# A change to a kernel

A Trainium2 kernel in Tile for eight cores. Each change is traced through the code before it is run; then its result is given, and at the end why.

## The inputs

From the reference program:

~~~python
kernel_name = 'mk_sandwich_d1_jaxref_r8_7b3f67'
_drawn_inputs = setup_float32
def setup_float32(seed: int=0):
    np.random.seed(seed)
    _w = jnp.asarray
    def _L0_attn_setup():
        import jax, jax.numpy as jnp
        import numpy as np
        B, S, D, H, HD = (2, 256, 128, 16, 64)
        key = jax.random.key(0)
        ks = jax.random.split(key, 5)
        sc = 1.0 / np.sqrt(D)
        return {'x': jax.random.normal(ks[0], (B, S, D), jnp.float32), 'Wq': jax.random.normal(ks[1], (D, H, HD), jnp.float32) * sc, 'bq': jnp.zeros((H, HD), jnp.float32), 'Wk': jax.random.normal(ks[2], (D, H, HD), jnp.float32) * sc, 'bk': jnp.zeros((H, HD), jnp.float32), 'Wv': jax.random.normal(ks[3], (D, H, HD), jnp.float32) * sc, 'bv': jnp.zeros((H, HD), jnp.float32), 'Wo': jax.random.normal(ks[4], (H, HD, D), jnp.float32) * (1.0 / np.sqrt(H * HD)), 'bo': jnp.zeros((D,), jnp.float32)}
    _L0_attn_in = _L0_attn_setup()
    def _L0_ffn_setup():
        import jax, jax.numpy as jnp
        import numpy as np
        D_MODEL, D_FF, RANK = (128, 512, 32)
        B, S = (4, 512)
        key = jax.random.key(0)
        ks = jax.random.split(key, 7)
        return {'x': jax.random.normal(ks[0], (B, S, D_MODEL), dtype=jnp.float32), 'U1': jax.random.normal(ks[1], (D_MODEL, RANK), dtype=jnp.float32) * 0.02, 'V1': jax.random.normal(ks[2], (RANK, D_FF), dtype=jnp.float32) * 0.02, 'b1': jnp.zeros((D_FF,), dtype=jnp.float32), 'U2': jax.random.normal(ks[3], (D_FF, RANK), dtype=jnp.float32) * 0.02, 'V2': jax.random.normal(ks[4], (RANK, D_MODEL), dtype=jnp.float32) * 0.02, 'b2': jnp.zeros((D_MODEL,), dtype=jnp.float32)}
    _L0_ffn_in = _L0_ffn_setup()
    _d = {'L0_attn_x': _L0_attn_in['x'], 'L0_attn_Wq': _L0_attn_in['Wq'], 'L0_attn_bq': _L0_attn_in['bq'], 'L0_attn_Wk': _L0_attn_in['Wk'], 'L0_attn_bk': _L0_attn_in['bk'], 'L0_attn_Wv': _L0_attn_in['Wv'], 'L0_attn_bv': _L0_attn_in['bv'], 'L0_attn_Wo': _L0_attn_in['Wo'], 'L0_attn_bo': _L0_attn_in['bo'], 'L0_ffn_U1': _L0_ffn_in['U1'], 'L0_ffn_V1': _L0_ffn_in['V1'], 'L0_ffn_b1': _L0_ffn_in['b1'], 'L0_ffn_U2': _L0_ffn_in['U2'], 'L0_ffn_V2': _L0_ffn_in['V2'], 'L0_ffn_b2': _L0_ffn_in['b2']}
    _x0 = _d['L0_attn_x']
    _d['L0_attn_x'] = jax.random.normal(jax.random.fold_in(jax.random.key(0), 1), (2, 2048, 128), dtype=_x0.dtype)
    del _x0
    return _d
def setup_float32(seed=0):
    import zlib
    import numpy as np
    out = dict(_drawn_inputs(seed))
    spreads = {'L0_attn_bq': (0.0, 0.269),
     'L0_attn_bk': (0.0, 0.8),
     'L0_attn_bv': (0.0, 0.1),
     'L0_attn_bo': (0.0, 0.1),
     'L0_ffn_b1': (0.0, 0.408),
     'L0_ffn_b2': (0.0, 0.1)}
    factors = {'L0_ffn_U1': 8.0, 'L0_ffn_V1': 8.0, 'L0_ffn_U2': 3.36, 'L0_ffn_V2': 2.795}
    for name, (base, spread) in spreads.items():
        noise = np.random.default_rng([zlib.crc32(name.encode()), seed]).standard_normal(out[name].shape)
        drawn = base * np.exp(spread * noise) if base else spread * noise
        out[name] = jnp.asarray(drawn.astype(out[name].dtype))
    for name, factor in factors.items():
        out[name] = (out[name] * factor).astype(out[name].dtype)
    return out
def setup_inputs():
    return {k: jnp.asarray(v).astype(jnp.bfloat16) for k, v in setup_float32(0).items()}
~~~

## The kernel

This version passes the check below. Parts that the changes do not touch are left out, as marked.

~~~python
import concourse.bass as bass
import concourse.tile as tile
from concourse import mybir
from concourse.masks import make_identity
F32 = mybir.dt.float32
BF16 = mybir.dt.bfloat16
I32 = mybir.dt.int32
OP = mybir.AluOpType
AF = mybir.ActivationFunctionType
AX = mybir.AxisListType
EPS = 1e-5
NB, S, D, H, HD, FF = 2, 2048, 128, 16, 64, 512
QB = 512
NT = S // QB
KT = S // 128
NCH = NB * NT
NF = NCH // 2
WPACK = 3 * 128 + 16
DEN_MAX = 1e28
def input_shard_spec():
    heads = ("core_a", "core_b", "hbm")
    return {
        "L0_attn_Wq": (None, heads, None),
        "L0_attn_Wk": (None, heads, None),
        "L0_attn_Wv": (None, heads, None),
        "L0_attn_bq": (heads, None),
        "L0_attn_bk": (heads, None),
        "L0_attn_bv": (heads, None),
    }
class Kernel:
    def __init__(self, tc, ins, out):
        self.tc, self.nc, self.ins, self.out = tc, tc.nc, ins, out
    def build(self):
        tc = self.tc
        with (
            tc.sbuf_pool(name="consts", bufs=1) as self.const,
            tc.sbuf_pool(name="acts", bufs=1) as self.acts,
            tc.sbuf_pool(name="work", bufs=2) as self.work,
            tc.sbuf_pool(name="small", bufs=3) as self.small,
            tc.psum_pool(name="ps_s", bufs=2) as self.ps_s,
            tc.psum_pool(name="ps_acc", bufs=1) as self.ps_acc,
            tc.psum_pool(name="ps_m", bufs=2) as self.ps_m,
        ):
            with (
                tc.sbuf_pool(name="pp", bufs=24) as self.pp,
                tc.sbuf_pool(name="tree", bufs=14) as self.tree,
                tc.manual_schedule(),
            ):
                self.attention()
            with tc.sbuf_pool(name="exact", bufs=1) as self.acts:
                self.fallback()
    def load_x(self, eng, b, g):
        t = self.const.tile([128, 4, D], BF16, name=f"xg{b}_{g}")
        eng.dma_start(
            out=t[:], in_=self.ins["L0_attn_x"][b, g * QB : (g + 1) * QB, :].rearrange("(p n) d -> p n d", n=4)
        )
        self.xg[b, g] = t
    def load_first(self):
        nc, const, ins = self.nc, self.const, self.ins
        self.xg, self.w, self.bqk = {}, {}, {}
        def weight(eng, nm):
            wt = const.tile([128, 128], BF16, name=f"w{nm}")
            eng.dma_start(out=wt[:], in_=ins["L0_attn_W" + nm].rearrange("d h k -> d (h k)"))
            self.w[nm] = wt
        def bias(eng, nm):
            bt = const.tile([128, 1], BF16, name=f"b{nm}")
            eng.dma_start(out=bt[:], in_=ins["L0_attn_b" + nm].rearrange("h (k o) -> (h k) o", o=1))
            self.bqk[nm] = bt
# ... lines 69 to 76 left out
        self.bvb = const.tile([128, 128], BF16, name="bvb")
# ... lines 78 to 83 left out
        self.rows = const.tile([1, 128 + 128 + 512], BF16, name="rows")
# ... lines 85 to 87 left out
    def first_consts(self):
        nc, const = self.nc, self.const
        self.ident = const.tile([128, 128], BF16, name="ident")
        make_identity(nc, self.ident[:])
        self.nhalf = const.tile([128, 16], F32, name="nhalf")
        nc.gpsimd.memset(self.nhalf[:], -0.5)
        self.epsc = const.tile([128, 1], F32, name="epsc")
        nc.gpsimd.memset(self.epsc[:], EPS)
        self.ones = const.tile([1, 128], BF16, name="ones")
        nc.gpsimd.memset(self.ones[:], 1.0)
        self.onec = const.tile([128, 1], BF16, name="onec")
        nc.gpsimd.memset(self.onec[:], 1.0)
    def load_late(self):
        nc, const, ins = self.nc, self.const, self.ins
        q = nc.sync
        self.wo0 = const.tile([128, 8, D], BF16, name="wo0")
        q.dma_start(out=self.wo0[:], in_=ins["L0_attn_Wo"].rearrange("(r h) k m -> (h k) r m", h=2))
        q.dma_start(out=self.bo, in_=ins["L0_attn_bo"].rearrange("(o k) -> o k", o=1))
        q.dma_start(out=self.b2, in_=ins["L0_ffn_b2"].rearrange("(o k) -> o k", o=1))
        q.dma_start(out=self.b1, in_=ins["L0_ffn_b1"].rearrange("(o k) -> o k", o=1))
        self.b1c = const.tile([128, 4], BF16, name="b1c")
        q.dma_start(out=self.b1c[:], in_=ins["L0_ffn_b1"].rearrange("(f p) -> p f", p=128))
        self.u1 = const.tile([128, 32], BF16, name="u1")
        q.dma_start(out=self.u1[:], in_=ins["L0_ffn_U1"][:, :])
        self.v1 = const.tile([32, FF], BF16, name="v1")
        q.dma_start(out=self.v1[:], in_=ins["L0_ffn_V1"][:, :])
        self.u2 = const.tile([128, 4, 32], BF16, name="u2")
        q.dma_start(out=self.u2[:], in_=ins["L0_ffn_U2"].rearrange("(f p) r -> p f r", p=128))
        self.v20 = const.tile([32, D], BF16, name="v20")
        q.dma_start(out=self.v20[:], in_=ins["L0_ffn_V2"][:, :])
        pid = q.partition_id()
        xr = ins["L0_attn_x"].rearrange("b (t p s) d -> (b t) s p d", s=8, p=64)
        self.xo = const.tile([128, NF, D], BF16, name="xo")
        for ch in range(NCH):
            f, cc = divmod(ch, 2)
            q.dma_start(
                out=self.xo[cc * 64 : cc * 64 + 64, f, :],
                in_=xr[ch, bass.ds(pid, 1), :, :].rearrange("s p d -> (s p) d"),
            )
    UNIT = 0.93
    def grab(self):
        me = object()
        self.waitq.append(me)
        while not self.free_at or self.waitq[0] is not me or min(self.free_at) > self.now + 0.6:
            yield
        self.waitq.pop(0)
        self.free_at.remove(min(self.free_at))
    def pe(self, cost, ready=0.0):
        while ready > self.now + 0.6 or self.pe_used + cost > self.pe_room:
            yield
        self.pe_used += cost
        return self.now + 0.8 + self.pe_used
    def tick(self, n=1.0):
        self.now += n * self.UNIT
        self.turn = not self.turn
        self.pe_used, self.pe_room = 0.0, 0.58 if self.turn else 0.0
    def dv(self, cost, ready=0.0):
        while ready > max(self.qv, self.now) + 0.6 or self.qv > self.now + 1.3:
            yield
        self.qv = max(self.qv, self.now, ready) + cost
        return self.qv + 0.1
    def po(self, cost, ready=0.0):
        while ready > max(self.qg, self.now) + 0.3 or self.qg > self.now + 2.5:
            yield
        self.qg = max(self.qg, self.now, ready) + cost
        return self.qg + 0.1
    def until(self, ready):
        while ready > self.now:
            yield
    def drop(self):
        self.free_at.append(self.qv + 0.1)
    def mm_tile(self, shape, dtype, name):
        return self.ps_m.tile(shape, dtype, name=name, tag="m")
    def centred(self, src, shape, name):
        nc, const = self.nc, self.const
        dst = const.tile(shape, BF16, name=name)
        n = shape[1] if len(shape) == 3 else 1
        m = const.tile([shape[0], n, 1], F32, name=name + "m")
        s3 = src if len(shape) == 3 else src.unsqueeze(1)
        d3 = dst[:] if len(shape) == 3 else dst[:].unsqueeze(1)
        nc.vector.tensor_reduce(out=m[:, :, 0], in_=s3, op=OP.add, axis=AX.X)
        nc.vector.scalar_tensor_tensor(
            d3, m[:].broadcast_to([shape[0], n, D]), -1.0 / D, s3, OP.mult, OP.add
        )
        return dst
    def prep_weights(self):
        nc, const = self.nc, self.const
        yield from self.dv(2.5)
        self.wo = self.centred(self.wo0[:], [128, 8, D], "wo")
        yield
        yield from self.dv(1.8)
        self.v2 = self.centred(self.v20[:], [32, D], "v2")
        self.bo_c = self.centred(self.bo, [1, D], "boc")
        self.b2_c = self.centred(self.b2, [1, D], "b2c")
        yield from self.grab()
        t = yield from self.pe(0.28)
        ps = self.mm_tile([32, 5, 128], BF16, "pt")
        nc.tensor.transpose(ps[:, 0, :], self.u1[:], self.ident[:])
        for f in range(4):
            nc.tensor.transpose(ps[:, 1 + f, :], self.u2[:, f, :], self.ident[:])
        ut = const.tile([32, 5, 128], BF16, name="ut")
        t = yield from self.dv(0.65, t)
        nc.vector.tensor_copy(ut[:], ps[:])
        self.drop()
        yield from self.grab()
        t1 = yield from self.pe(0.28, t)
        self.w1 = const.tile([128, FF], BF16, name="w1")
        ps = self.mm_tile([128, FF], F32, "pw1")
        nc.tensor.matmul(ps[:], lhsT=ut[:, 0, :], rhs=self.v1[:], start=True, stop=True)
        yield from self.dv(0.65, t1)
        nc.vector.tensor_copy(self.w1[:], ps[:])
        self.drop()
        yield from self.grab()
        t = yield from self.pe(0.28, t)
        self.w2 = const.tile([128, 4, D], BF16, name="w2")
        ps = self.mm_tile([128, 4, D], F32, "pw2")
        for f in range(4):
            nc.tensor.matmul(ps[:, f, :], lhsT=ut[:, 1 + f, :], rhs=self.v2[:], start=True, stop=True)
        yield from self.dv(1.3, t)
        nc.vector.tensor_copy(self.w2[:], ps[:])
        self.w2h = const.tile([128, 4, D], BF16, name="w2h")
        nc.vector.tensor_scalar(self.w2h[:], ps[:], 0.5, None, OP.mult)
        self.drop()
    def norm_stats(self, srcs, parts, tag):
        nc, sm, v = self.nc, self.small, self.nc.vector
        n = len(srcs)
        st = sm.tile([128, n, 6], F32, name="st", tag="st" + tag)
        mv = sm.tile([128, n, 2], F32, name="mv", tag="mv" + tag)
        r = sm.tile([128, 2, n], F32, name="rs", tag="rs" + tag)
# ... lines 217 to 221 left out
        nc.gpsimd.tensor_tensor(r[:parts, 1, :], r[:parts, 0, :], self.nhalf[:parts, :n], OP.pow)
        return mv[:parts, :, 0], r[:parts, 1, :]
    def neg_shift(self, mean, r, tag):
        nb = self.small.tile([128, 4], F32, name="nb", tag="nb" + tag)
        n = mean.shape[-1]
        self.nc.vector.scalar_tensor_tensor(nb[:, :n], mean, -1.0, r, OP.mult, OP.mult)
        return nb
    def stats_only(self, b, g, ns, st):
        if st is None:
            st = self.small.tile([128, 4, 6], F32, name="st", tag="stx")
        for n in ns:
            self.nc.vector.bn_stats(st[:, n, :], self.xg[b, g][:, n, :])
        return st
    def stats_close(self, b, g, st):
        v = self.nc.vector
        mv = self.small.tile([128, 4, 2], F32, name="mv", tag="mvx")
        r = self.small.tile([128, 2, 4], F32, name="rs", tag="rsx")
        for n in range(4):
            v.bn_aggr(mv[:, n, :], st[:, n, :])
        v.tensor_scalar(r[:, 0, :], mv[:, :, 1], EPS, None, OP.add)
        self.nc.gpsimd.tensor_tensor(r[:, 1, :], r[:, 0, :], self.nhalf[:, :4], OP.pow)
        self.st[b, g] = mv[:, :, 0], r[:, 1, :]
    def stats4(self, b, g):
        st = self.stats_only(b, g, range(4), None)
        mv = self.small.tile([128, 4, 2], F32, name="mv", tag="mvx")
        for n in range(4):
            self.nc.vector.bn_aggr(mv[:, n, :], st[:, n, :])
        return mv
    def group_stats(self, b, g):
        xg = self.xg[b, g]
        self.st[b, g] = self.norm_stats([xg[:, n, :] for n in range(4)], 128, "x")
    def group_nb(self, b, g):
        self.nb[b, g] = self.neg_shift(*self.st[b, g], "x")
    def group_norm(self, b, g, eng, eng2=None):
        r, nb = self.st[b, g][1], self.nb[b, g]
        xn = self.work.tile([128, 4, D], BF16, name="xn", tag="xn", bufs=4)
        for n in range(4):
            (eng2 if eng2 and n < 2 else eng).tensor_scalar(
                xn[:, n, :], self.xg[b, g][:, n, :], r[:, n : n + 1], nb[:, n : n + 1], OP.mult, OP.add
            )
        self.xn[b, g] = xn
    def group_T(self, b, g):
        ps = self.mm_tile([128, 4, 128], BF16, "pxT")
        for n in range(4):
            self.nc.tensor.transpose(ps[:, n, :], self.xn[b, g][:, n, :], self.ident[:])
        return ps
    def group_T_evac(self, b, g, ps):
        dst = self.xnT[b][:, g * QB : (g + 1) * QB].rearrange("d (p n) -> d n p", n=4)
        self.nc.vector.tensor_copy(dst, ps[:])
    def proj_qk(self, b, g, nm):
        ps = self.mm_tile([128, QB], F32, "pqk")
        self.nc.tensor.matmul(
            ps[:], lhsT=self.w[nm][:], rhs=self.xnT[b][:, g * QB : (g + 1) * QB], start=True, stop=True
        )
        return ps
    def proj_qk_evac(self, b, g, nm, ps, on_act=False):
        dst = (self.qT if nm == "q" else self.kT)[b, g]
        self.ready.add((nm, b, g))
        if on_act:
            self.nc.scalar.activation(dst[:], ps[:], AF.Identity, bias=self.bqk[nm][:], scale=1.0)
        else:
            self.nc.vector.tensor_scalar(dst[:], ps[:], self.bqk[nm][:], None, OP.add)
    def proj_v(self, b, g):
        nc = self.nc
        ps = self.mm_tile([128, 4, 128], F32, "pv")
        for n in range(4):
            k = g * 4 + n
            nc.tensor.matmul(
                ps[:, n, :], lhsT=self.xnT[b][:, k * 128 : (k + 1) * 128], rhs=self.w["v"][:], start=True, stop=True
            )
        return ps
    def proj_v_evac(self, b, g, ps):
        self.nc.vector.tensor_tensor(
            self.vv[b, g][:], ps[:], self.bvb[:].unsqueeze(1).broadcast_to([128, 4, 128]), OP.add
        )
        self.ready.add(("v", b, g))
    def group(self, b, g, q_too=True):
        t = 2.4 if (b, g) == (0, 1) else 0.0
        if (b, g) not in self.st:
            t = yield from self.dv(1.35)
            self.group_stats(b, g)
            self.qg = max(self.qg, self.now, t) + 1.0
            t = self.qg + 0.1
        if (b, g) not in self.xn:
            t = yield from self.dv(0.1, t)
            self.group_nb(b, g)
            t = yield from self.po(1.7, t)
            self.group_norm(b, g, self.nc.gpsimd)
        yield from self.grab()
        t = yield from self.pe(0.28, t)
        ps = self.group_T(b, g)
        t = yield from self.dv(0.62, t)
        self.group_T_evac(b, g, ps)
        self.drop()
        yield from self.grab()
        tk = yield from self.pe(0.28, t)
        ps = self.proj_qk(b, g, "k")
        yield from self.dv(0.66, tk)
        self.proj_qk_evac(b, g, "k", ps)
        self.drop()
        yield from self.grab()
        tv = yield from self.pe(0.28, t)
        ps = self.proj_v(b, g)
        yield from self.dv(0.66, tv)
        self.proj_v_evac(b, g, ps)
        self.drop()
        if q_too:
            yield from self.group_q(b, g)
    def group_q(self, b, g):
        yield from self.grab()
        t = yield from self.pe(0.28)
        ps = self.proj_qk(b, g, "q")
        yield from self.dv(0.66, t)
        self.proj_qk_evac(b, g, "q", ps)
        self.drop()
    def qk_mm(self, s, ch, j, h, m):
        b, t = divmod(ch, NT)
# ... lines 339 to 341 left out
        self.nc.tensor.matmul(
            s[64 * m : 64 * m + 64, h, :],
            lhsT=k[hs, c0 : c0 + 64],
            rhs=self.qT[b, t][hs, :],
            start=True,
            stop=True,
            tile_position=(64 * h, 64 * m),
        )
    def av_mm(self, acc, ch, j, p, h, m):
        v = self.vv[ch // NT, j // 4]
        ms = slice(64 * m, 64 * m + 64)
        hs = slice(64 * h, 64 * h + 64)
        self.nc.tensor.matmul(
            acc[m][hs, :],
            lhsT=v[ms, j % 4, hs],
            rhs=p[ms, h, :],
            start=(j == 0),
            stop=(j == KT - (2 if ch == NCH - 1 and m == 0 else 1)),
            tile_position=(64 * m, 64 * h),
        )
    def av_last(self, acc, ch, j, p):
        v = self.vv[ch // NT, j // 4]
        for h in range(2):
            hs = slice(64 * h, 64 * h + 64)
            self.nc.tensor.matmul(
                acc[1][hs, :], lhsT=v[:, j % 4, hs], rhs=p[:, h, :], start=False, stop=True, tile_position=(0, 64 * h)
            )
    def av(self, acc, ch, j, p):
        for h in range(2):
            for m in range(2):
                self.av_mm(acc, ch, j, p, h, m)
    def den_mm(self, den, leaves, k):
        t, h = divmod(k, 2)
        n = len(leaves)
        for i, lf in enumerate(leaves):
            self.nc.tensor.matmul(
                den[:, k : k + 1],
                lhsT=lf[:, h, t * 128 : t * 128 + 128],
                rhs=self.onec[:],
                start=i == 0,
                stop=i == n - 1,
            )
    def scale_rows(self, ch, den):
        nc = self.nc
        rd = self.small.tile([128, 8], BF16, name="rd", tag="rd")
        with nc.allow_low_precision("softmax denominators feed a bf16 product"):
            nc.vector.reciprocal(rd[:], den[:])
        nc.vector.tensor_tensor(self.dens[:, ch, :], rd[:], den[:], OP.max)
        return rd
    def spread(self, rd):
        rb = self.mm_tile([128, 4, 128], F32, "rb")
        self.spread_to(rb, rd)
        return rb
    def spread_to(self, rb, rd):
        for k in range(8):
            t, h = divmod(k, 2)
            self.nc.tensor.matmul(
                rb[64 * h : 64 * h + 64, t, :],
                lhsT=rd[:, k : k + 1].broadcast_to([128, 64]),
                rhs=self.ident[:],
                start=True,
                stop=True,
                tile_position=(0, 64 * h),
            )
    def finish(self, ch, o, t_o):
        u0 = self.u
        while len(self.leaves[ch]) < 5:
            yield
        u1 = self.u
        yield from self.grab()
        den = self.mm_tile([128, 8], F32, "den")
        for t in range(4):
            for k in (2 * t, 2 * t + 1):
                e = yield from self.pe(0.14, self.leaf_at[ch])
                self.den_mm(den, self.leaves[ch], k)
        e = yield from self.dv(0.12, e)
        rd = self.scale_rows(ch, den)
        self.drop()
        yield from self.grab()
        e = yield from self.pe(0.28, e)
        rb = self.spread(rd)
        e = yield from self.dv(0.65, max(e, t_o))
        ot = self.scaled(rb, o)
        self.drop()
        yield from self.po(0.1, e)
        self.exchange(ch, ot)
        print("FIN", ch, u0, u1, self.u, round(self.now, 1), round(self.qv, 1), round(self.qg, 1))
        if ch % 2 == 1:
            yield from self.ffn(ch // 2, e + 2.5)
    def exchange(self, ch, ot):
        f, cc = divmod(ch, 2)
        sem = self.cc.sems[ch]
        self.cc.remote_dma_broadcast_einops(
            self.recv[f][:, :, cc * 64 : cc * 64 + 64], ot[:], remote_sem=sem, rearrange="R q S c -> S q R c"
        )
        self.cc.wait_inc(sem, 16, acquire=[self.recv[f][:, :, cc * 64 : cc * 64 + 64]])
    def rows_stats(self, src, ready):
        t = yield from self.dv(0.55, ready)
        res = self.norm_stats([src], 128, "f")
        self.qg = max(self.qg, self.now, t) + 0.55
        return res, self.qg + 0.1
    def ffn(self, f, t):
        nc = self.nc
# ... lines 445 to 449 left out
        y = self.mm_tile([n, D], F32, "y")
        nc.tensor.matmul(y[:], lhsT=self.ones[:, :n], rhs=self.bo_c[:], start=True, stop=False)
        for c in range(8):
            nc.tensor.matmul(y[:], lhsT=recv[:, c, :], rhs=self.wo[:, c, :], start=False, stop=(c == 7))
            if c == 3:
                t = yield from self.pe(0.3)
        (_, rs), t = yield from self.rows_stats(y[:], t)
        x1 = self.work.tile([128, D], F32, name="x1", tag="x1")
# ... lines 458 to 461 left out
        xn = self.work.tile([128, D], BF16, name="xn2", tag="xn2")
# ... lines 463 to 468 left out
        xnT = self.work.tile([128, n], BF16, name="xn2T", tag="xn2T")
# ... lines 470 to 474 left out
        for k in range(4):
            t1 = yield from self.pe(0.08, t)
            nc.tensor.matmul(u[:, k, :], lhsT=self.w1[:, k * 128 : k * 128 + 128], rhs=xnT[:], start=True, stop=True)
        uh = self.work.tile([128, 4, n], F32, name="uh", tag="uh")
        t = yield from self.dv(0.62, t1)
# ... lines 480 to 482 left out
        z = self.work.tile([128, 4, n], F32, name="z", tag="z")
# ... lines 484 to 488 left out
        nc.scalar.activation(z[:], z[:], AF.Tanh)
        self.now += 0.52
        gl = self.work.tile([128, 4, n], BF16, name="gl", tag="gl")
        t = yield from self.dv(0.62, self.now + 0.1)
        v.scalar_tensor_tensor(gl[:], z[:], 1.0, uh[:], OP.add, OP.mult)
        yield from self.grab()
        t = yield from self.pe(0.28, t)
        fp = self.mm_tile([n, D], F32, "fp")
        nc.tensor.matmul(fp[:], lhsT=self.ones[:, :n], rhs=self.b2_c[:], start=True, stop=False)
        for k in range(4):
            nc.tensor.matmul(fp[:], lhsT=gl[:, k, :], rhs=self.w2h[:, k, :], start=False, stop=(k == 3))
        (_, rs), t = yield from self.rows_stats(fp[:], t)
        fin = self.work.tile([128, D], BF16, name="fin", tag="fin")
        t = yield from self.dv(0.27, t)
        v.scalar_tensor_tensor(fin[:], fp[:], rs, x1[:], OP.mult, OP.add)
        self.drop()
        yield from self.po(0.1, t)
        self.gather(f, fin)
        print("FFN", f, self.u)
        yield from self.until(t + 3)
        self.store(f, nc.scalar if self.u == NCH * KT - 1 else nc.sync)
    def gather(self, f, fin):
        sem = self.cc.sems[NCH + f]
        self.cc.remote_dma_broadcast_einops(self.every[f][:], fin[:], remote_sem=sem, repeat="R p f -> S p R f")
        self.cc.wait_inc(sem, 16, acquire=[self.every[f][:]])
    def store(self, f, eng):
        b, t = divmod(2 * f, NT)
        eng.dma_start(
            out=self.out[b, t * QB : (t + 2) * QB, :].rearrange("(p s) d -> p s d", s=8), in_=self.every[f][:]
        )
    def scaled(self, rb, o):
        ot = self.work.tile([128, 8, 64], BF16, name="ot", tag="ot")
        self.nc.vector.tensor_tensor(
            ot[:].rearrange("p s c -> p c s"),
            rb[:, :, :].rearrange("p t (c s) -> p (t c) s", s=8),
            o[:].rearrange("p (c s) -> p c s", s=8),
            OP.mult,
        )
        return ot
    def heat(self, n):
        for _ in range(n):
            self.nc.tensor.matmul(self.hot, lhsT=self.warm[:, 0:128], rhs=self.warm[:], start=True, stop=True)
    def early_den(self):
        yield from self.grab()
        self.tden = self.mm_tile([128, 8], F32, "tden")[:, :]
        ch = NCH - 1
        for k in range(5):
            while len(self.leaves[ch]) <= k:
                yield
            yield from self.pe(0.2, self.leaf_at[ch])
            self.tail_den([self.leaves[ch][k]], first=(k == 0))
            self.tden_done = k + 1
    def tail_den(self, leaves, first=False, last=False):
        for i, lf in enumerate(leaves):
            for k in range(8):
                t, h = divmod(k, 2)
                self.nc.tensor.matmul(
                    self.tden[:, k : k + 1],
                    lhsT=lf[:, h, t * 128 : t * 128 + 128],
                    rhs=self.onec[:],
                    start=first and i == 0 and k == 0,
                    stop=last and i == len(leaves) - 1 and k == 7,
                )
    def background(self, tasks, t):
        while self.now < t:
            self.now += 0.3
            self.pe_used, self.pe_room = 0.0, 0.4
            self.step(tasks)
    def tail_stats(self, src):
        sm, v = self.small, self.nc.vector
        st = sm.tile([128, 1, 6], F32, name="st", tag="stf")
        mv = sm.tile([128, 1, 2], F32, name="mv", tag="mvf")
        r = sm.tile([128, 1], F32, name="rst", tag="rst")
        v.bn_stats(st[:, 0, :], src)
        v.bn_aggr(mv[:, 0, :], st[:, 0, :])
        self.nc.scalar.activation(r[:], mv[:, :, 1], AF.Sqrt, bias=self.epsc[:], scale=1.0)
        rr = sm.tile([128, 1], F32, name="rsr", tag="rsr")
        v.reciprocal(rr[:], r[:])
        return mv[:, :, 0], rr[:]
    def tail(self, acc, tasks):
        nc = self.nc
        v, g, te = nc.vector, nc.gpsimd, nc.tensor
        f, n = NF - 1, 128
        s0 = self.s0
        s1 = self.ps_s.tile([128, 2, QB], F32, name="s", tag="s")
        y, u = s0[:, 0, 0:128], s0[:, 1, :].rearrange("p (k n) -> p k n", k=4)
        fp, rb, self.hot = y, s1[:, 0, :].rearrange("p (t c) -> p t c", t=4), s1[:, 1, :]
        t0 = self.now + self.UNIT
        rd = self.small.tile([128, 8], BF16, name="rd", tag="rd")
        with nc.allow_low_precision("softmax denominators feed a bf16 product"):
            v.reciprocal(rd[:], self.tden)
        o = self.work.tile([128, QB], F32, name="o", tag="o")
        v.tensor_tensor(o[:], acc[1][:], self.a0[:], OP.add)
        self.spread_to(rb, rd)
        ot = self.scaled(rb, o)
        self.exchange(NCH - 1, ot)
        v.tensor_tensor(self.dens[:, NCH - 1, :], rd[:], self.tden, OP.max)
        te.matmul(y, lhsT=self.ones[:, :n], rhs=self.bo_c[:], start=True, stop=False)
        for k in range(4):
            te.matmul(
                u[:, k, :], lhsT=self.b1[:, k * 128 : k * 128 + 128], rhs=self.ones[:, :n], start=(k == 0), stop=False
            )
        self.heat(3)
        self.send_flags()
        self.qv = max(self.qv, t0 + 2.8)
        self.background(tasks, t0 + 3.0)
        nc.scalar.preload_act_table(AF.Sqrt)
        recv = self.recv[f]
        for c in range(8):
            te.matmul(y, lhsT=recv[:, c, :], rhs=self.wo[:, c, :], start=False, stop=(c == 7))
        _, rs = self.tail_stats(y)
        self.heat(3)
        x1 = self.work.tile([128, D], F32, name="x1", tag="x1")
# ... lines 602 to 605 left out
        xn = self.work.tile([128, D], BF16, name="xn2", tag="xn2")
# ... lines 607 to 609 left out
        xnT = self.work.tile([128, n], BF16, name="xn2T", tag="xn2T")
        v.tensor_copy(xnT[:], pt[:])
        for k in range(4):
            te.matmul(
                u[:, k, :], lhsT=self.w1[:, k * 128 : k * 128 + 128], rhs=xnT[:], start=False, stop=(k == 3)
            )
        te.matmul(fp, lhsT=self.ones[:, :n], rhs=self.b2_c[:], start=True, stop=False)
        self.background(tasks, t0 + 12.0)
        self.heat(1)
        gl = self.work.tile([128, 4, n], BF16, name="gl", tag="gl")
        nc.scalar.activation(gl[:], u, AF.Gelu_apprx_tanh)
        nc.scalar.preload_act_table(AF.Sqrt)
        for k in range(4):
            te.matmul(fp, lhsT=gl[:, k, :], rhs=self.w2[:, k, :], start=False, stop=(k == 3))
        _, rs = self.tail_stats(fp)
        fin = self.work.tile([128, D], BF16, name="fin", tag="fin")
        v.scalar_tensor_tensor(fin[:], fp, rs, x1[:], OP.mult, OP.add)
        self.gather(f, fin)
        while tasks:
            self.background(tasks, self.now + 0.1)
        self.store(f, nc.sync)
        self.count_flags()
    def send_weights(self):
        nc = self.nc
        self.bvc = self.const.tile([128, 1], BF16, name="bvc")
        nc.sync.dma_start(out=self.bvc[:], in_=self.ins["L0_attn_bv"].rearrange("h (k o) -> (h k) o", o=1))
        pack = self.const.tile([128, WPACK], BF16, name="pack")
        nc.gpsimd.memset(pack[:, 384:], 0.0)
# ... lines 638 to 644 left out
    def send_flags(self):
        nc = self.nc
        v = nc.vector
        ok = self.small.tile([128, NCH * 8], BF16, name="ok")
        v.tensor_scalar(ok[:], self.dens[:].rearrange("p c k -> p (c k)"), DEN_MAX, None, OP.is_le)
        okm = self.small.tile([128, 1], F32, name="okm")
        v.tensor_reduce(out=okm[:], in_=ok[:], op=OP.min, axis=AX.X)
        okw = self.small.tile([128, 16], BF16, name="okw")
        v.tensor_copy(okw[:], okm[:].broadcast_to([128, 16]))
        sem = self.cc.sems[NCH + NF + 1]
        self.cc.remote_dma_broadcast_einops(self.flags_all[:], okw[:], remote_sem=sem, repeat="R p f -> S p R f")
        self.cc.wait_inc(sem, 16, acquire=[self.flags_all[:]])
    def count_flags(self):
        nc = self.nc
        m = self.small.tile([128, 1], F32, name="okr")
        nc.vector.tensor_reduce(out=m[:], in_=self.flags_all[:], op=OP.min, axis=AX.XY)
        mb = self.small.tile([128, 1], BF16, name="okb")
        nc.vector.tensor_copy(mb[:], m[:])
        ps = self.mm_tile([1, 1], F32, "cnt")
        nc.tensor.matmul(ps[:], lhsT=mb[:], rhs=self.onec[:], start=True, stop=True)
        self.count = self.const.tile([1, 1], I32, name="count")
        nc.vector.tensor_copy(self.count[:], ps[:])
    def fallback(self):
        nc, tc = self.nc, self.tc
        good = nc.values_load(self.count[:], min_val=0, max_val=128)
        with tc.If(good < 128):
            self.exact()
    def exact(self):
        nc, tc, a = self.nc, self.tc, self.acts
        v, act, te = nc.vector, nc.scalar, nc.tensor
        xs = a.tile([128, S], BF16, name="xs")
        ws = a.tile([128, WPACK], BF16, name="ws")
        bias = a.tile([128, 4], F32, name="biasf")
        wos = a.tile([128, D], BF16, name="wos")
        qT = a.tile([128, S], BF16, name="qTe")
        kT = a.tile([128, S], BF16, name="kTe")
        vt = a.tile([128, KT, 128], BF16, name="vte")
        yacc = a.tile([128, NB * KT, D], F32, name="yacc")
        qz = [a.tile([128, 128], BF16, name=f"qz{h}") for h in range(2)]
        pe = a.tile([128, S], BF16, name="pex")
        pT = a.tile([128, KT, 128], BF16, name="pTe")
        oT = a.tile([128, 128], BF16, name="oTe")
        sml = a.tile([128, 8], F32, name="smle")
# ... lines 688 to 690 left out
        with tc.For_i(0, NB * 8, 1) as it:
# ... lines 692 to 696 left out
            for g in range(NT):
                for i, dst in enumerate((qT, kT)):
                    ps = self.mm_tile([128, QB], F32, "pe")
                    te.matmul(
                        ps[:], lhsT=ws[:, i * 128 : i * 128 + 128], rhs=xs[:, g * QB : (g + 1) * QB], start=True, stop=True
                    )
                    v.tensor_scalar(dst[:, g * QB : (g + 1) * QB], ps[:], bias[:, i : i + 1], None, OP.add)
                ps = self.mm_tile([128, 4, 128], F32, "pe")
                for n in range(4):
                    k = g * 4 + n
                    te.matmul(
                        ps[:, n, :], lhsT=xs[:, k * 128 : k * 128 + 128], rhs=ws[:, 256:384], start=True, stop=True
                    )
                v.tensor_copy(vt[:, g * 4 : g * 4 + 4, :], ps[:])
            with tc.For_i(0, KT, 1) as qt:
                for h in range(2):
                    hs = slice(64 * h, 64 * h + 64)
                    v.tensor_copy(qz[h][hs, :], qT[hs, bass.ds(qt * 128, 128)])
                    sc = [self.ps_s.tile([128, 2, QB], F32, name="s", tag="s") for _ in range(2)]
                    for g in range(NT):
                        te.matmul(
                            sc[g // 2][:, g % 2, :], lhsT=qz[h][:], rhs=kT[:, g * QB : (g + 1) * QB], start=True, stop=True
                        )
                    for i in range(2):
# ... lines 721 to 745 left out
                ps = self.mm_tile([128, D], F32, "pe")
                te.matmul(ps[:], lhsT=oT[:], rhs=wos[:], start=True, stop=True)
                row = yacc[:].rearrange("p t d -> p (t d)")[:, bass.ds((b * KT + qt) * D, D)]
                v.tensor_tensor(row, row, ps[:], OP.add)
        x_rows = self.ins["L0_attn_x"].rearrange("b s d -> (b s) d")
        out_rows = self.out.rearrange("b s d -> (b s) d")
        xt = a.tile([128, D], BF16, name="xte")
        yt = a.tile([128, D], F32, name="yte")
        x1 = a.tile([128, D], F32, name="x1e")
        xn = a.tile([128, D], BF16, name="xne")
        xnT = a.tile([128, D], BF16, name="xnTe")
        gl = a.tile([128, 4, 128], BF16, name="gle")
        fin = a.tile([128, D], BF16, name="fine")
        with tc.For_i(0, NB * KT, 1) as it:
            nc.sync.dma_start(out=xt[:], in_=x_rows[bass.ds(it * 128, 128), :])
            ps = self.mm_tile([128, D], F32, "pe")
            te.matmul(ps[:], lhsT=self.ones[:], rhs=self.bo_c[:], start=True, stop=True)
            v.tensor_tensor(yt[:], yacc[:].rearrange("p t d -> p (t d)")[:, bass.ds(it * D, D)], ps[:], OP.add)
            _, rs = self.norm_stats([yt[:]], 128, "f")
# ... lines 765 to 771 left out
            for k in range(4):
                ks = slice(k * 128, k * 128 + 128)
                te.matmul(ps[:, k, :], lhsT=self.b1[:, ks], rhs=self.ones[:], start=True, stop=False)
                te.matmul(ps[:, k, :], lhsT=self.w1[:, ks], rhs=xnT[:], start=False, stop=True)
            act.activation(gl[:], ps[:], AF.Gelu_apprx_tanh)
            ps = self.mm_tile([128, D], F32, "pe")
            te.matmul(ps[:], lhsT=self.ones[:], rhs=self.b2_c[:], start=True, stop=False)
            for k in range(4):
                te.matmul(ps[:], lhsT=gl[:, k, :], rhs=self.w2[:, k, :], start=False, stop=(k == 3))
            _, rs = self.norm_stats([ps[:]], 128, "f")
            v.scalar_tensor_tensor(fin[:], ps[:], rs, x1[:], OP.mult, OP.add)
            nc.sync.dma_start(out=out_rows[bass.ds(it * 128, 128), :], in_=fin[:])
    def attention(self):
        nc, tc, a = self.nc, self.tc, self.acts
        self.nb, self.st, self.xn, self.xnT, self.qT, self.kT, self.vv = {}, {}, {}, {}, {}, {}, {}
        self.xnT_all = a.tile([128, NB * S], BF16, name="xnT")
        self.w_all = a.tile([128, 8, WPACK], BF16, name="w_all")
        self.flags_all = a.tile([128, 8, 16], BF16, name="flags_all")
        self.dens = a.tile([128, NCH, 8], F32, name="dens")
        for b in range(NB):
            self.xnT[b] = self.xnT_all[:, b * S : (b + 1) * S]
            for g in range(NT):
                self.qT[b, g] = a.tile([128, QB], BF16, name=f"qT{b}_{g}")
                self.kT[b, g] = a.tile([128, QB], BF16, name=f"kT{b}_{g}")
                self.vv[b, g] = a.tile([128, 4, 128], BF16, name=f"v{b}_{g}")
        self.recv = [a.tile([128, 8, 128], BF16, name=f"recv{f}") for f in range(NF)]
        self.every = [a.tile([128, 8, D], BF16, name=f"every{f}") for f in range(NF)]
        self.waitq = []
        self.free_at = [0.0, 0.0]
        self.now, self.qv, self.qg = 0.0, 0.0, 0.0
        self.pe_used, self.pe_room, self.turn = 0.0, 0.0, False
        self.ready = set()
        self.load_first()
        self.first_consts()
        shared = [t[:] for t in self.recv + self.every + [self.w_all, self.flags_all]]
        with tc.collective(replica_groups=[list(range(8))], shared_outs=shared, sems=NCH + NF + 2) as self.cc:
            self.main_loop()
    def main_loop(self):
        nc = self.nc
        units = [(ch, j) for ch in range(NCH) for j in range(KT)]
        NU = len(units)
# ... lines 813 to 817 left out
        self.warm = self.const.tile([128, QB], BF16, name="warm")
        v.memset(self.warm[:], 0.0)
        wps = self.ps_acc.tile([128, QB], F32, name="acc0")
# ... lines 821 to 826 left out
        xn = self.work.tile([128, 4, D], BF16, name="xn", tag="xn", bufs=4)
        ps = self.mm_tile([128, 4, 128], BF16, "pxT")
        dst = self.xnT[0][:, 0:QB].rearrange("d (p n) -> d n p", n=4)
        for n in (0, 2, 1, 3):
            if n < 2:
                v.tensor_scalar(xn[:, n, :], self.xg[0, 0][:, n, :], r[:, n : n + 1], nb[:, n : n + 1], OP.mult, OP.add)
            else:
                act.activation(
                    xn[:, n, :], self.xg[0, 0][:, n, :], AF.Identity, bias=nb[:, n : n + 1], scale=r[:, n : n + 1]
# ... lines 836 to 845 left out
        v.tensor_scalar(kd[:, 0:256], pk[:, 0:256], self.bqk["k"][:], None, OP.add)
        self.proj_qk_evac(0, 0, "q", pq, on_act=True)
        v.tensor_scalar(kd[:, 256:512], pk[:, 256:512], self.bqk["k"][:], None, OP.add)
        self.ready.add(("k", 0, 0))
        self.heat(2)
        ss = {}
        for u in range(2):
            ss[u] = self.ps_s.tile([128, 2, QB], F32, name="s", tag="s")
# ... lines 854 to 860 left out
        self.group_T_evac(0, 1, px1)
        self.now, self.qv, self.qg = -self.UNIT, 2.0, 0.9
        hold = {}
        def dve(c):
            self.qv = max(self.qv, self.now + 0.9) + c
        def h_nb(g):
            self.group_nb(0, g)
            self.group_norm(0, g, nc.gpsimd)
            self.qg = max(self.qg, self.now) + 1.8
        def h_k(g):
            self.proj_qk_evac(0, g, "k", self.proj_qk(0, g, "k"))
            hold[g] = self.proj_v(0, g)
            dve(0.66)
        def h_v(g):
            self.proj_v_evac(0, g, hold[g])
            dve(0.6)
        def h_T(g):
            self.group_T_evac(0, g, self.group_T(0, g))
            dve(0.6)
        def h_s(g):
            self.group_stats(0, g)
            dve(1.2)
            self.qg = max(self.qg, self.qv) + 1.0
        hooks = {
            1: [(h_nb, 2)],
# ... lines 886 to 889 left out
            6: [(h_v, 2)],
            8: [(h_T, 3)],
            9: [(h_k, 3)],
            10: [(h_v, 3)],
            15: [(lambda _: self.send_weights(), 0)],
        }
        self.load_late()
        tasks = []
        starts = {}
        def at(u, gen):
            starts.setdefault(u, []).append(gen)
        at(11, self.group_q(0, 1))
        at(18, self.group_q(0, 2))
        at(30, self.group_q(0, 3))
        at(14, self.prep_weights())
        self.early = self.early_den()
        at(119, self.early)
        self.tden, self.tden_done = None, 0
        for g in range(4):
            at(24 + 8 * g, self.group(1, g))
        l1q, l2q = [], []
        nodes1 = {}
        def leaf(ch, t, ready):
            self.leaves[ch].append(t)
            self.leaf_at[ch] = max(self.leaf_at.get(ch, 0), ready)
        def tree_add(ch, i, p0, p1):
            t = self.tree.tile([128, 2, QB], BF16, name="t1", tag="t1", bufs=11)
            nc.vector.tensor_tensor(t[:], p0[:], p1[:], OP.add)
            self.qv = max(self.qv, self.now) + 0.61
            if ch == NCH - 1 and i >= 4:
                leaf(ch, t, self.qv + 0.1)
            elif i in (0, 2, 4):
                nodes1[ch, i] = t
            elif i in (1, 3, 5):
                l2q.append((self.qv + 0.1, ch, nodes1.pop((ch, i - 1)), t))
            else:
                leaf(ch, t, self.qv + 0.1)
        def tree_step(force=False):
            while l1q and (self.qv < self.now + 0.8 or len(l1q) > (8 if self.u < 20 else 3) or force):
                tree_add(*l1q.pop(0))
            while l2q and ((l2q[0][0] < max(self.qg, self.now) and self.qg < self.now + 0.7) or force):
                r, ch, t0, t1 = l2q.pop(0)
                t = self.tree.tile([128, 2, QB], BF16, name="t2", tag="t2", bufs=12)
                nc.gpsimd.tensor_tensor(t[:], t0[:], t1[:], OP.add)
                self.qg = max(self.qg, self.now, r) + 2.1
                leaf(ch, t, self.qg + 0.1)
        acc, prev, todo = None, None, []
        for u, (ch, j) in enumerate(units):
            self.u = u
            self.tick()
            if u >= NU - 2:
                self.pe_room = 0.6
            for fn, g in hooks.pop(u, []):
                fn(g)
            tasks[:0] = starts.pop(u, []) if u > 100 else []
            tasks += starts.pop(u, [])
            self.step(tasks)
            need = [("v", ch // NT, j // 4)]
            if u + 2 < NU:
                c2, j2 = units[u + 2]
                need += [("k", c2 // NT, j2 // 4), ("q", c2 // NT, c2 % NT)]
            while not self.ready.issuperset(need):
                self.late.append((u, [x for x in need if x not in self.ready]))
                self.tick(0.2)
                self.pe_room = 0.58
                self.step(tasks)
            if j == 0:
                last_acc = acc
                acc = [self.ps_acc.tile([128, QB], F32, name=f"acc{m}") for m in range(2)]
            p = self.pp.tile([128, 2, QB], BF16, name="p", tag="p")
            nc.scalar.activation(p[:], ss.pop(u)[:], AF.Exp, scale=0.125)
            nxt = None
            if u + 2 < NU:
                nxt = ss[u + 2] = self.ps_s.tile([128, 2, QB], F32, name="s", tag="s")
# ... lines 964 to 966 left out
            if u == NU - 1:
                self.av(*todo.pop(0))
                tree_step(True)
                print("LATE", self.late, "left", len(tasks))
                self.s0 = self.ps_s.tile([128, 2, QB], F32, name="s", tag="s")
                tasks = [t for t in tasks if t is not self.early]
                if self.tden is None:
                    self.tden = self.mm_tile([128, 8], F32, "tden")[:, :]
                self.tail_den(self.leaves[ch][self.tden_done :] + [prev], first=self.tden_done == 0)
                self.a0 = self.work.tile([128, QB], F32, name="a0", tag="a0")
                nc.vector.tensor_copy(self.a0[:], acc[0][:])
                self.qv = max(self.qv, self.now + 0.5) + 0.65
                self.tail_den([p], last=True)
                self.av_last(acc, ch, j, p)
                break
            todo.append((acc, ch, j, p))
            while len(todo) > 1 and (j != 1 or ch == 0):
                self.av(*todo.pop(0))
            if ch == NCH - 1 and j >= 14:
                pass
            elif j % 2 == 1:
                l1q.append((ch, j // 2, prev, p))
            prev = p
            if j == 0 and ch > 0:
                acc0 = last_acc
                a0 = self.work.tile([128, QB], F32, name="a0", tag="a0")
                nc.vector.tensor_copy(a0[:], acc0[0][:])
                o = self.work.tile([128, QB], F32, name="o", tag="o")
                nc.vector.tensor_tensor(o[:], acc0[1][:], a0[:], OP.add)
                self.qv = max(self.qv, self.now + self.UNIT + 0.6) + 1.25
                tasks.insert(0, self.finish(ch - 1, o, self.qv + 0.1))
            tree_step()
        self.tail(acc, tasks)
    def step(self, tasks):
        for gen in list(tasks):
            try:
                next(gen)
            except StopIteration:
                tasks.remove(gen)
def kernel(tc, ins, outs):
    Kernel(tc, ins, outs[0]).build()
~~~

## The check

Each version is built for the chip and then run in the instruction-level simulator with its race detector on. The run must end, and the outputs must be finite and agree with the reference within bounds. A version can fail by a data race, a semaphore race, a deadlock, NaN or inf, wrong values, a read of memory that it has not written, or a refusal by the build. The simulator fills memory that was never written with NaN and refuses most reads of bytes that still belong to an earlier tile. Tile gives a tile its slot at its first write; tiles of one tag take their slots in the order in which the code first writes them, while other ready work may be reordered; a deadlock over slots is found when the kernel is built. The race detector takes semaphore waits and drains, with what follows from them, as order. Queue order serves between TensorE's matmuls and transposes, except in the row-tile case below; on another engine it does not order a compute instruction's write after an earlier compute instruction's read, whatever the distance. It also counts as data races, when nothing orders them, two engines on one PSUM bank and 32-partition quadrant, reads included; two matmuls from different row tiles of one tiling mode into one bank and quadrant; and two Pool instructions in which different Q7 cores both read or both write the same 16 partitions, the cores being counted from each operand's start partition. A wait on an engine's compute instruction covers its earlier compute instructions. Most reads of SBUF or PSUM bytes last written under another tensor's name are refused, padding included.

## Change 1, to the kernel above

~~~diff
--- before.py
+++ after.py
@@ -140,7 +140,7 @@
     def tick(self, n=1.0):
         self.now += n * self.UNIT
         self.turn = not self.turn
-        self.pe_used, self.pe_room = 0.0, 0.58 if self.turn else 0.0
+        self.pe_used, self.pe_room = 0.0, 0.6 if self.turn else 0.0
     def dv(self, cost, ready=0.0):
         while ready > max(self.qv, self.now) + 0.6 or self.qv > self.now + 1.3:
             yield
@@ -506,6 +506,8 @@
         self.gather(f, fin)
         print("FFN", f, self.u)
         yield from self.until(t + 3)
+        while self.hold:
+            yield
         self.store(f, nc.scalar if self.u == NCH * KT - 1 else nc.sync)
     def gather(self, f, fin):
         sem = self.cc.sems[NCH + f]
@@ -573,7 +575,7 @@
         s1 = self.ps_s.tile([128, 2, QB], F32, name="s", tag="s")
         y, u = s0[:, 0, 0:128], s0[:, 1, :].rearrange("p (k n) -> p k n", k=4)
         fp, rb, self.hot = y, s1[:, 0, :].rearrange("p (t c) -> p t c", t=4), s1[:, 1, :]
-        t0 = self.now + self.UNIT
+        t0, self.hold = self.now + self.UNIT, True
         rd = self.small.tile([128, 8], BF16, name="rd", tag="rd")
         with nc.allow_low_precision("softmax denominators feed a bf16 product"):
             v.reciprocal(rd[:], self.tden)
@@ -625,6 +627,7 @@
         fin = self.work.tile([128, D], BF16, name="fin", tag="fin")
         v.scalar_tensor_tensor(fin[:], fp, rs, x1[:], OP.mult, OP.add)
         self.gather(f, fin)
+        self.hold = False
         while tasks:
             self.background(tasks, self.now + 0.1)
         self.store(f, nc.sync)
@@ -796,7 +799,7 @@
                 self.vv[b, g] = a.tile([128, 4, 128], BF16, name=f"v{b}_{g}")
         self.recv = [a.tile([128, 8, 128], BF16, name=f"recv{f}") for f in range(NF)]
         self.every = [a.tile([128, 8, D], BF16, name=f"every{f}") for f in range(NF)]
-        self.waitq = []
+        self.waitq, self.hold = [], False
         self.free_at = [0.0, 0.0]
         self.now, self.qv, self.qg = 0.0, 0.0, 0.0
         self.pe_used, self.pe_room, self.turn = 0.0, 0.0, False
@@ -906,7 +909,7 @@
         at(119, self.early)
         self.tden, self.tden_done = None, 0
         for g in range(4):
-            at(24 + 8 * g, self.group(1, g))
+            at(20 + 7 * g, self.group(1, g))
         l1q, l2q = [], []
         nodes1 = {}
         def leaf(ch, t, ready):
@@ -951,7 +954,7 @@
             while not self.ready.issuperset(need):
                 self.late.append((u, [x for x in need if x not in self.ready]))
                 self.tick(0.2)
-                self.pe_room = 0.58
+                self.pe_room = 0.6
                 self.step(tasks)
             if j == 0:
                 last_acc = acc
~~~

### Trace

1. The hunks in order.
 - `tick`: the PE budget on alternate ticks goes from 0.58 to 0.6. It shifts when generators emit matmuls. No buffer is named.
 - `ffn`: a `while self.hold: yield` goes before `self.store(f, ...)`. It touches the DMA that reads `every[f]`.
 - `tail`: `self.hold = True` at entry, and False after `self.gather(f, fin)`.
 - `attention`: `self.hold` starts False.
 - `main_loop`: `group(1, g)` starts at 20, 27, 34, 41 instead of 24, 32, 40, 48. It moves uses of tags `stx`, `mvx`, `rsx`, `nbx`, `xn`, `m`, and writes of `xnT_all`, `kT`, `vv`, `qT` for batch 1.
 - the late loop: `pe_room` 0.6.

2. Budget arithmetic. `pe` yields while `self.pe_used + cost > self.pe_room`. Two costs of 0.28 give 0.56, and four of 0.14 give 0.56, both accepted before and after. 0.28 with 0.3 makes 0.58, which in floating point may sit just above the old limit and is now accepted. Two of 0.3 now fit as well. Three of 0.2 give 0.6000000000000001, still refused. The largest single cost, 0.4, fits either limit, so no task starves. The effect is a slightly denser PE order.

3. Does a denser PE order break an accumulation? `ffn` opens `y` with `start=True` and may yield at `c == 3`, with other PE work in between. Each `mm_tile` result owns whole banks in `ps_m`, and the Trainium skill's PSUM page states that a `first_mm` clears bits only in its own 2 KiB bank and written quadrants. Work interleaved there goes to other tiles, so `y` keeps its partial sum. `den_mm` finishes its whole leaf loop for one column before yielding, so a later column's start does not hurt it.

4. The `hold` flag as a possible endless loop. It is initialised in `attention` before `main_loop`, so every read finds it. Inside `tail`, `background(tasks, t0 + 3.0)` adds 0.3 to `self.now` each trip whatever the tasks do, so it ends; the call for `t0 + 12.0` likewise. `self.hold = False` precedes `while tasks:`, the only loop that needs the tasks to finish. A held `ffn` thus resumes on the first trip. The flag cannot hang the build.

5. What does a held `ffn` still own? The lines before are `v.scalar_tensor_tensor(fin[:], ...)`, `self.drop()`, the `po` wait, `self.gather(f, fin)` and `until`. Its `fp` slot is already returned, so no `m` grab is blocked by the hold. It is not in `waitq`. `fin` was read by the issued gather.

6. The moved store. Which f can it be? `finish` runs `ffn` for ch 1, 3, 5, so f = 0, 1, 2; ch 7 goes through `tail`. `finish(5)` enters at u = 96, so only f = 2 can reach the tail. Its read is `self.every[2][:]`, filled by `gather(2, fin)`, which carried `wait_inc(sem, 16, acquire=[self.every[f][:]])` with `sems[NCH + 2]`. The last `gather` writes `every[3]` with `sems[NCH + 3]`. Different buffer, different semaphore. The output rows differ too: f = 2 writes `out[1, 0:1024]` and f = 3 writes `out[1, 1024:2048]`. Issuing the store later removes no wait; it still follows its own acquire, and it remains inside the collective scope. `self.u` is 127 there, so it sits on the scalar queue, after the tail's activations.

7. Earlier groups: are inputs produced? `group(1, 0)` at u = 20 reads `xg[1, 0]`, a const tile written by `load_x`; the calls for batch 1 lie in omitted lines. Every DMA of `load_first` is issued before `main_loop`, and the DMA wait comes from Tile's tracking. `ident`, `w["k"]`, `w["v"]` and `bvb` were already used by batch 0. Destinations are named per (b, g), or a separate 512-column slice of `xnT_all`, so no batch 0 reader shares them.

8. Slots of `xn`, four buffers. Batch 0 takes four in order; `group(1, 0)` takes the first again. Its old reader is the transpose of group (0, 0), before the unit loop. (1, 3) reuses that of (0, 3), whose `h_T` is hook 8. From u = 20 on all these readers are already emitted.

9. Small tags, three buffers. `rsx` and `nbx` of (1, 0) are last read by `group_norm(1, 0)`. A fourth allocation before that needs (1, 3)'s statistics at u >= 41, 21 units or about 19.5 time units later. The gates between are only DVE and Pool backlog, around 1.3 and 2.5 units. Order of allocation within the tags stays (1, 0), (1, 1), (1, 2), (1, 3).

10. PSUM slots of tag `m`, two buffers. Between `grab` and `drop` each task in the printed chain holds one, and `waitq` is first come, first served. `group` never holds two: transpose, evacuation, drop, then k, drop, v, drop. With `prep_weights` (u = 14), `group_q(0, 2)` (u = 18) and `finish(0)` (u = 16) there are now four contenders near u = 20. Each in turn evacuates and returns its slot, so the queue moves. `drop` appends a time but follows the emitted evacuation, so the program order has reader before the next writer.

11. Does the crowding make an operand late? q(0, 2) is needed at u = 30 and q(0, 3) at u = 46. If late, `while not self.ready.issuperset(need)` ticks and steps until it is ready, so `qk_mm` is never emitted before its operands. k(1, 0) is needed near u = 62, well after a start at 20.

12. Tree pools under the new Pool load. A t1 write needing a release by an add emitted later would be a slot deadlock if that add waits for the write or for work behind it. Per group the Pool model charges 1.0 + 1.7 = 2.7 in 7 x 0.93 = 6.5; per chunk the t2 adds charge 3 x 2.1 = 6.3 in 14.9. Together about 83 per cent, below saturation, so `l2q` drains. A pessimistic count of t1: two leaves of the last chunk, six in `l2q`, one node, making nine against 11. `finish` must lag far into the next chunk to exceed that, and it needs about four ticks of PE time for `den`. For `p`, `len(l1q) > 3` forces the adds, so roughly eight to ten of 24 are live from u = 20. t2 grows by three per chunk against 12.

13. Tail interplay. `early_den` is removed from `tasks` at u = 127; were it still in `waitq`, later grabs would stick. It starts at 119 ahead of other tasks, and the starts at 20 to 41 end long before. Slightly larger PE room helps `finish(6)` rather than delaying it. The held `ffn` no longer grabs. Omitted parts of `tail` and `ffn` are not judged.

14. Weighing. No operand, shape or wait changes; only emission order does. The riskiest access is the t1 slot reuse with Pool busier from u = 20, closed by the count in step 12; next is the late read of `every[2]`, closed by its own `wait_inc(... acquire=...)`. The remaining risk is a slot cycle from the new order. The forecast is that the version passes.

Verdict before the run: it passes the check (chance of passing: 86 in 100).

### Result

The version deadlocked.

~~~text
concourse.bass_interp.DeadlockException: Deadlock detected!
Tile o_1560 (needed by I-1561, InstTensorTensor from kernel.py::998) is waiting for a slot of tag 'o' (without tag= or offset=, a tile's tag is its name) of pool 'work' (bufs=2); all of that tag's slots are held by o_1238, o_937.
Tile acc1_1546 (needed by I-1591, InstMatmult from kernel.py::354) is waiting for a slot of tag 'acc1' (without tag= or offset=, a tile's tag is its name) of pool 'ps_acc' (bufs=1); all of that tag's slots are held by acc1_1224.
If the tiles on a line above must be live at the same time, raise bufs= for their tag or give some of them another tag.
Core 0, ins I-1570, InstReciprocal from kernel.py::388 deadlocked waiting for instruction I-1561, InstTensorTensor from kernel.py::998 to start in instruction I-1570
Core 0, ins I-1571, InstTensorTensor from kernel.py::389 deadlocked waiting for instruction I-1570, InstReciprocal from kernel.py::388 to complete in instruction I-1571
Core 0, ins I-1582, InstTensorTensor from kernel.py::523 deadlocked waiting for instruction I-1571, InstTensorTensor from kernel.py::389 to start in instruction I-1582
Core 0, ins I-1592, InstMatmult from kernel.py::354 deadlocked waiting for instruction I-1591, InstMatmult from kernel.py::354 to start in instruction I-1592
Core 0, ins I-1593, InstMatmult from kernel.py::354 deadlocked waiting for instruction I-1591, InstMatmult from kernel.py::354 to start in instruction I-1593
Core 0, ins I-1595, InstMatmult from kernel.py::354 deadlocked waiting for instruction I-1591, Inst
~~~

## Trying a fix

`o_1560`, written by I-1561 (line 998), finds both slots of `o` held by `o_1238` and `o_937`, the sums of the two preceding chunks. A sum is freed by `scaled` in its `finish`; that read (I-1582, line 523) and its reciprocal I-1570 follow I-1561 on the DVE queue. `acc1_1546` is secondary: I-1561 reads `acc1_1224`. The message is cut at I-1595. `finish` first waits for five leaves, a queued `m` grab, eight `den` columns and DVE room; `20 + 7 * g` crowds all four, likely the trigger. The emission loop never waits for `finish`, so the next chunk's `o` can be emitted first. Ids 1562 to 1590 fit two units plus one `finish`, two units late. A third `o` slot covers this lag and keeps the schedule; the write in `tail` shares the tag.

~~~diff
--- before.py
+++ after.py
@@ -43,5 +43,5 @@
         ):
             with (
-                tc.sbuf_pool(name="pp", bufs=24) as self.pp,
+                tc.sbuf_pool(name="pp", bufs=23) as self.pp,
                 tc.sbuf_pool(name="tree", bufs=14) as self.tree,
                 tc.manual_schedule(),
@@ -580,5 +580,5 @@
         with nc.allow_low_precision("softmax denominators feed a bf16 product"):
             v.reciprocal(rd[:], self.tden)
-        o = self.work.tile([128, QB], F32, name="o", tag="o")
+        o = self.work.tile([128, QB], F32, name="o", tag="o", bufs=3)
         v.tensor_tensor(o[:], acc[1][:], self.a0[:], OP.add)
         self.spread_to(rb, rd)
@@ -995,5 +995,5 @@
                 a0 = self.work.tile([128, QB], F32, name="a0", tag="a0")
                 nc.vector.tensor_copy(a0[:], acc0[0][:])
-                o = self.work.tile([128, QB], F32, name="o", tag="o")
+                o = self.work.tile([128, QB], F32, name="o", tag="o", bufs=3)
                 nc.vector.tensor_tensor(o[:], acc0[1][:], a0[:], OP.add)
                 self.qv = max(self.qv, self.now + self.UNIT + 0.6) + 1.25
~~~

I-1561 gets a third slot, so `acc1_1224` is released and the late `scaled` at I-1582 can run. The extra 2 KiB per partition is paid by one `p` slot: with at most eight queued pairs, about 19 of 23 are live. The new risks are a later `finish` lagging past a third chunk, and a `t1` shortage of the same origin that this message hid. Both look unlikely, since the batch 1 groups end before the later chunks. Chance of passing: 77 in 100.

The patched version passed the check.

The run confirms that a third `o` slot removes the deadlock; it was not run on a chip. It cures the fault and keeps the whole change, but gives up one `p` slot, which no run tested alone. Nothing yet bounds the lag. "Ids 1562 to 1590 fit two units plus one `finish`" is false: the 40 `den` matmuls do not fit in 29 ids, so only the end of a `finish` does. That count also guesses at lines 964 to 966.

## Why change 1 failed

Tag `o` has two slots (`work`, `bufs=2`), and under `tc.manual_schedule()` the emitted order stands. So each `finish` must emit `scaled` within two chunks, 32 units, of its own sum. The loop tests `self.ready` for q, k and v, and nothing there stands for `o`.

By the kernel's own model, a group costs DVE 1.35 + 0.1 + 0.62 + 3 × 0.66 = 4.05 per 6.51, or 0.62. Tree adds, `o` and `finish` add 4.88 + 1.25 + 0.77 = 6.9 per 14.88, or 0.46. The sum, about 1.09, leaves out `prep_weights` and `ffn`, so a backlog over that stretch is likely. At `24 + 8 * g` it was about 1.01, which is no slack either. The lighter load alone protected these lines; there was no guard.

On a chip. The build stops while the instructions are being ordered, so no program exists and nothing reaches a chip.

The trace in hindsight. Step 10 went wrong: "Each in turn evacuates and returns its slot, so the queue moves." Moving was taken for moving in time, and no step counted tag `o`. The printed lines showed two buffers, one `o` per chunk and a read only in `scaled`. The question was whether `finish` always emits `scaled` within 32 units.

Step 12 came closest, but it summed the load of Pool alone and counted only the tags t1, t2 and `p`. Its "about four ticks of PE time for `den`" left out the five-leaf wait, two `grab` calls and the `dv` gates. It also read 83 per cent as draining, though `po` admits work up to 2.5 ahead while the t2 add needs `self.qg < self.now + 0.7`.

Step 14 therefore ranked the wrong accesses first: the t1 reuse and the `every[2]` read. Its remaining risk, "a slot cycle from the new order", was the right kind of fault, but it was tied to no tag and not followed up. The patched version passes with the new starts and budgets in place, so a third `o` slot was enough for this order. The exact lag was not run by hand, and the message does not name the chunk.

To carry over. When starts or budgets of background tasks move in a hand-ordered kernel, list every tag that the main loop writes on a fixed beat and a queued task frees, and check the task's worst lag, on each engine and slot queue, against `bufs` times the beat.
